# A change to a kernel

A Trainium2 kernel in raw Bass. Each change is traced through the code before it is run; then its result is given, and at the end why.

## The inputs

From the reference program:

~~~python
kernel_name = 'mk_perceiver_d1_seqx_r4_7f30c4'
~~~

The reference program's inputs, by name, type and shape:

~~~text
x: float32 [16, 64, 256]
ctx_1024: float32 [16, 1024, 256]
L0_xattn_cos: float32 [1024, 32]
L0_xattn_sin: float32 [1024, 32]
L0_xattn_ln_lat_g: float32 [256]
L0_xattn_ln_lat_b: float32 [256]
L0_xattn_ln_ctx_g: float32 [256]
L0_xattn_ln_ctx_b: float32 [256]
L0_xattn_Wq: float32 [256, 1024]
L0_xattn_Wkv: float32 [256, 2048]
L0_xattn_Wo: float32 [1024, 256]
L0_xattn_bo: float32 [256]
L0_attn_Wqkv: float32 [768, 256]
L0_attn_bqkv: float32 [768]
L0_attn_Wout: float32 [256, 256]
L0_attn_bout: float32 [256]
L0_attn_proj: float32 [16, 16, 64]
L0_ffn_Wg: float32 [256, 8]
L0_ffn_W1: float32 [8, 256, 1024]
L0_ffn_b1: float32 [8, 1024]
L0_ffn_W2: float32 [8, 1024, 256]
L0_ffn_b2: float32 [8, 256]
~~~

## The kernel

This version passes the check below. Parts that the changes do not touch are left out, as marked.

~~~python
from contextlib import ExitStack
import numpy as np
import concourse.bass as bass
from concourse import mybir
F32 = mybir.dt.float32
F32R = mybir.dt.float32r
U32 = mybir.dt.uint32
I32 = mybir.dt.int32
ALU = mybir.AluOpType
ACT = mybir.ActivationFunctionType
P = 128
B, N, D = 16, 64, 256
S = 1024
H, DH = 16, 64
HALF = DH // 2
INNER = H * DH
KC = D // P
PAIRS = H // 2
ST = S // P
TOK = B * N
TT = TOK // P
STEPS = B * PAIRS
QUADS = STEPS // 4
HT = ST // 2
HALF_S = S // 2
# ... lines 26 to 40 left out
AH, AD, AM = 16, 16, 64
# ... lines 42 to 44 left out
def build(nc, x, ctx_1024, cos, sin, lat_g, lat_b, ctx_g, ctx_b, Wq, Wkv, Wo, bo, Wqkv, bqkv, Wout, bout, proj,
          Wg, W1, b1, W2, b2, out):
    with ExitStack() as ctx:
# ... lines 48 to 64 left out
        with ExitStack() as turning:
            xt = sb("xt", [P, D // HALF, HT, HALF], F32, turning)
# ... lines 67 to 79 left out
        before = sb("before", [P, TT + 1, E])
# ... lines 81 to 84 left out
        wk_hi = sb("wk_hi", [P, KC, INNER], F32R, xattn)
        wk_lo = sb("wk_lo", [P, KC, INNER], F32R, xattn)
# ... lines 87 to 92 left out
        xc = sb("xc", [P, 3, 2, HT, D], F32R, xattn)
# ... lines 94 to 117 left out
        p_hi = sb("p_hi", [P, 2, 2, HT, D], F32R, xattn)
        with ExitStack() as rounding:
            pr = sb("pr", [P, 2, 2, HT, D], F32, rounding)
        p_lo = sb("p_lo", [P, 2, 2, HT, D], F32R, xattn)
        xl = raw[:, 1]
        qo = sb("qo", [P, PAIRS, TOK], F32, xattn)
# ... lines 124 to 180 left out
        wo = sb("wo", [P, PAIRS, D], F32, lin)
# ... lines 182 to 198 left out
        bank = ctx.enter_context(nc.psum_tensor("bank", [P, 8, 512], F32))
        flat = bank[:].rearrange("p a b -> p (a b)")
        psK, psS = flat[:, 0:1024], flat[:, 1024:2048]
        psZ, psT = (bank[:, 6], bank[:, 7]), bank[:, 5]
# ... lines 203 to 238 left out
        q_ps, q_act = sem("q_ps"), sem("q_act")
# ... lines 240 to 245 left out
        z_ps, zt_done, o_ps, o_half, o_sum, o_done = (
            sem(n) for n in ("z_ps", "zt_done", "o_ps", "o_half", "o_sum", "o_done"))
        part_hi_done, part_lo_done, h_split = sem("part_hi_done"), sem("part_lo_done"), sem("h_split")
        y_ps, y_done, bo_ld, x2_ld, xbo_done = (sem(n) for n in ("y_ps", "y_done", "bo_ld", "x2_ld", "xbo_done"))
        def wait(eng, s, count):
            if count > 0:
                eng.wait_ge(s, count)
        def there(j):
            return 0 <= j < STEPS
        def due(j, first):
            return j >= first and (j - first) % 4 == 0 and (j - first) // 4 < QUADS
        def expert_of(eng, g):
            return eng.value_load(group_expert[0:1, g:g + 1], min_val=0, max_val=E - 1)
        def tile_at(n):
            return n // HT % 3, n % HT
        def tile_cols(whole, t):
            return whole.rearrange("p k (i t s) -> p k i t s", t=HT, s=HALF)[:, :, :, t]
        def by_tile(whole):
            return whole.rearrange("p (t i s) -> p t i s", t=HT, s=HALF)
# ... lines 265 to 277 left out
        def half_of(j):
            return 2 * (j // PAIRS) + j % 4 // 2
        def pairs_of(j):
            return [j % PAIRS // 4 * 4 + j % 2 * 2 + a for a in range(2)]
        def last_key(h):
            return h // 2 * PAIRS + 5 + h % 2 * 2
# ... lines 284 to 297 left out
        def wq_high(n):
            return wq_part(p_hi, n)
        def wq_low(n):
            return wq_part(p_lo, n)
        def lat_parts(part):
            return xc[:, 2, part].rearrange("p t d -> p (t d)").rearrange("p (k n) -> p k n", k=KC)
        def lat_part(part, u):
            return lat_parts(part)[:, :, u * P:(u + 1) * P]
# ... lines 306 to 311 left out
        def _(sp):
            def context(b, i):
                tiles = slice(2 * i, 2 * i + 2)
# ... lines 315 to 317 left out
            for i in range(2):
                half = slice(i * TT // 2, (i + 1) * TT // 2)
# ... lines 320 to 336 left out
            def step(j):
                h = half_written(j)
                if h:
                    sp.wait_ge(xt_done, HT * (h - 1))
                    wait(sp, xt_moved, 80 * (h - 2))
# ... lines 342 to 344 left out
                if due(j, 6):
                    n = (j - 6) // 4
                    sp.wait_ge(zt_done, 2 * n + 2)
                    wait(sp, lsum_ld, 64 * n)
                    sp.dma_start(l_parts[:], zt[P - 1:P, KC - 1].rearrange("o (p e) -> o p e", e=4)).then_inc(lsum_ld, 16)
                if there(j + 4):
                    i = j % 2
                    sp.wait_ge(kw_done, 2 * (j + 5))
                    wait(sp, kr_done, j + 3)
# ... lines 354 to 356 left out
                if due(j, 7):
# ... lines 358 to 365 left out
                if due(j, 8):
                    n = (j - 8) // 4
                    sp.wait_ge(lsum_ld, 64 * n + 32)
                    wait(sp, o_done, n)
# ... lines 370 to 376 left out
            for j in range(STEPS + 5):
# ... lines 378 to 384 left out
                if j in (STEPS - 14, STEPS - 12):
                    i = (j - STEPS + 14) // 2
                    half = slice(i * TT // 2, (i + 1) * TT // 2)
                    sp.wait_ge(x_lo_done, TILES - 2 * ST + (i + 1) * HT)
                    sp.wait_ge(xt_done, TILES - 3 * ST + (i + 1) * HT)
# ... lines 390 to 395 left out
                if j in (STEPS - 5, STEPS - 4):
                    half = slice((j - STEPS + 5) * PAIRS // 2, (j - STEPS + 6) * PAIRS // 2)
                    sp.wait_ge(z_ps, STEPS - PAIRS)
# ... lines 399 to 454 left out
        def _(pool):
# ... lines 456 to 466 left out
            for c in range(2):
                t = slice(c * TT // 2, (c + 1) * TT // 2)
# ... lines 469 to 481 left out
            def keys_summed(j):
                if there(j + 2):
                    i = j % 2
                    pool.wait_ge(ku_done, 2 * (j + 3))
                    wait(pool, p_lo_done, j)
# ... lines 487 to 497 left out
            def rows_low(j):
                if there(j + 4):
                    n, t = tile_at(j + 4)
                    pool.wait_ge(x_hi_done, j + 5)
                    pool.tensor_tensor(xc[:, n, 1, t, 0:D - 1], raw[:, (j + 4) // ST % 2, (j + 4) % ST, 0:D - 1], xc[:, n, 0, t, 0:D - 1].bitcast(F32),
# ... lines 503 to 512 left out
            for c in range(2):
                t = slice(c * ST // 2, (c + 1) * ST // 2)
# ... lines 515 to 524 left out
            deviations(-2)
            rows_low(-2)
            keys_summed(-1)
            deviations(-1)
            rows_low(-1)
            for j in range(STEPS):
                keys_summed(j)
                deviations(j)
                rows_low(j)
                if j == STEPS - 2:
                    pool.wait_ge(s_ps, STEPS - 3)
                    pool.memset(vbd[:], 0.0).then_inc(vbd_ones, 1)
                    pool.wait_ge(vbd_ones, 1)
                    for b in range(2):
                        at = b * (AD + 1) + AD
                        pool.memset(vbd[b * N:(b + 1) * N, :, :, at:at + 1], 1.0).then_inc(vbd_ones, 1)
                        pool.wait_ge(vbd_ones, b + 2)
            def moment_scale(c, t):
                pool.wait_ge(l_stats[c], t + 1)
                pool.tensor_tensor(vpe[:, c, t:t + 1], mom[:, c, t, 1:2], cvec[:, 1:2], ALU.add).then_inc(l_var[c], 1)
                pool.wait_ge(l_var[c], t + 1)
                pool.tensor_tensor(rsd[:, c, t:t + 1], vpe[:, c, t:t + 1], cvec[:, 0:1], ALU.pow).then_inc(l_rstd[c], 1)
            def output_bias(t):
                if t == 0:
                    pool.wait_ge(bo_ld, 32)
                pool.wait_ge(xn_done[0], t + 1)
                pool.tensor_tensor(raw[:, 0, t], raw[:, 0, t], bout_all[:], ALU.add).then_inc(x1b_done, 1)
            def scatter(t):
                if t == 0:
                    pool.wait_ge(fill_st, 16 * (QUADS + 1))
                pool.wait_ge(slot_done, t + 1)
                if t == EARLY_TILES:
                    for g in range(EARLY):
                        pool.wait_ge(xs_ld[g], 16)
                pool.wait_ge(second_done, t + 1)
                for k in range(TOPK):
                    pool.indirect_dma_start(x_slots, bass.IndirectOffsetOnAxis(ap=slot[:, k, t:t + 1], axis=0), xn_all[:, k, t], None).then_inc(scattered, 16)
            moment_scale(0, 0)
            output_bias(0)
            moment_scale(0, 1)
            for s in range(TT + 1):
                if 2 <= s <= TT - 2:
                    moment_scale(0, s + 1)
                if 0 <= s - 1:
                    moment_scale(1, s - 1)
                if 0 <= s - 2:
                    scatter(s - 2)
                if s == 0:
                    moment_scale(0, 2)
                if s + 1 < TT:
                    output_bias(s + 1)
            def add_rows(g):
                pool.wait_ge(ys_done, g + 1)
                if g >= 1:
                    pool.wait_ge(ys_st, 16 * g)
                pool.indirect_dma_start(acc, bass.IndirectOffsetOnAxis(ap=result_no[:, g % 2:g % 2 + 1], axis=0), ys[:, g % 2], None,
                                        bounds_check=TOK - 1, oob_is_err=False, compute_op=ALU.add).then_inc(ys_st, 16)
            pool.wait_ge(acc_st, 16 * TT)
            add_rows(0)
            scatter(TT - 1)
            for g in range(1, GROUPS):
                add_rows(g)
        @block.scalar
        def _(act):
            act.wait_ge(fill_done, 2)
            for f, tab in enumerate((ctab, stab)):
                act.wait_ge(tab_ps, f + 1)
                act.copy(tab[:], (psK, psS)[f]).then_inc(tab_done, 1)
            act.wait_ge(tab_ps, 3)
            act.copy(vecs[:].rearrange("p v k -> p (v k)"), psZ[0][:, 0:4 * KC]).then_inc(vec_done, 1)
            def lat_turned(t):
                act.wait_ge(latT_ps, t + 1)
                for k in range(1 if t < TT // 2 else KC):
                    last = act.activation(latT[:, k, t * P:(t + 1) * P], lat_bank(t, k), ACT.Identity,
                                          bias=vecs[:, 1, k:k + 1], scale=vecs[:, 0, k:k + 1])
                last.then_inc(latT_done, 1)
            def key_weights(k):
                act.wait_ge(wk_ld, 16)
                act.copy(wk_hi[:, k], wk_raw[:, k]).then_inc(wk_hi_done, 1)
            def biases():
# ... lines 605 to 611 stand in the diff
                if c == KC - 1:
                    wait(act, lsum_ld, 64 * n - 48)
                act.copy(zt[:, c], psZ[c]).then_inc(zt_done, 1)
            def normalised(j):
                for n in stats_at(j - 1):
                    i = n % 2
                    x_ = raw[:, n // ST % 2, n % ST]
                    act.wait_ge(shift_done, n + 1 - ST)
                    if n == ST:
                        act.wait_ge(xhat_done, ST)
                    act.activation(x_, x_, ACT.Identity, bias=shift[:, i:i + 1], scale=rstd[:, i:i + 1]).then_inc(xhat_done, 1)
            def rows_high(j):
                if there(j + 4):
                    n, t = tile_at(j + 4)
                    act.wait_ge(xhat_done, j + 5)
                    if t == 0 and j + 4 >= 3 * HT:
                        h = (j + 4) // HT - 3
                        act.wait_ge(z_ps, h // 2 * PAIRS + h % 2 * 2 + 6)
                    act.copy(xc[:, n, 0, t, 0:D - 1], raw[:, (j + 4) // ST % 2, (j + 4) % ST, 0:D - 1]).then_inc(x_hi_done, 1)
            def context_high(t):
                n, at = tile_at(t)
                low = tile_cols(low_as_read(n), at)
                act.wait_ge(xT_ps, t + 1)
                for k in range(KC):
                    last = act.activation(low[:, k], psT[:, k * P:(k + 1) * P].rearrange("p (i s) -> p i s", s=HALF), ACT.Identity,
                                          bias=vecs[:, 3, k:k + 1], scale=vecs[:, 2, k:k + 1])
                last.then_inc(ctf_done, 1)
                act.wait_ge(ctf_done, t + 1)
                act.copy(tile_cols(ct[:, n, 0], at), low).then_inc(ct_hi_done, 1)
            def half_high(h):
                low = low_as_read(h)
                act.wait_ge(xt_moved, 80 * (h - 1))
                for k in range(KC):
                    last = act.activation(low[:, k], low[:, k], ACT.Identity, bias=vecs[:, 3, k:k + 1], scale=vecs[:, 2, k:k + 1])
                last.then_inc(ctf_done, 1)
                act.wait_ge(ctf_done, ST + h - 1)
                act.copy(ct[:, h % 3, 0], low).then_inc(ct_hi_done, HT)
            def exponential(j):
                act.wait_ge(s_ps, j + 1)
                wait(act, z_ps, j // 2 * 2 - 2)
                act.activation(step_part(pr, j).rearrange("p (t h c) -> p h t c", h=2, c=P), heads[j % 2].rearrange("p h (t c) -> p h t c", c=P),
                               ACT.Exp, scale=SCALE).then_inc(exp_done, 1)
            def weights_high(j):
# ... lines 655 to 662 stand in the diff
                    wait(act, o_done, n)
                    act.copy(o_part[:], out_bank(n)).then_inc(o_half, 1)
                if j == STEPS - 2:
                    weights_turned(3)
                    weights_turned(4)
# ... lines 668 to 673 stand in the diff
                if half_written(j - 1):
                    half_high(half_written(j - 1))
                loads(j)
                if j == STEPS - 4:
                    act.wait_ge(tab_ps, 4)
                    act.copy(vecs2[:], bank[:, 1, 0:E * FT + 4]).then_inc(vec_done, 1)
                    weights_turned(0)
                if j == STEPS - 2:
                    weights_turned(5)
                    weights_turned(6)
# ... lines 684 to 691 stand in the diff
                if j == STEPS - 3:
                    weights_turned(1)
                    weights_turned(2)
                if j == STEPS - 1:
                    weights_turned(7)
            def loads(j):
                if j >= -1 and j % 2 == 1 and (j + 1) // PAIRS + 2 < B:
                    b, i = (j + 1) // PAIRS + 2, (j + 1) % PAIRS // 2
                    if j + 1 < ST:
                        act.wait_ge(xT_ps, j + 3)
                    else:
                        act.wait_ge(xt_done, j + 3 - ST)
                    act.wait_ge(x_lo_done, j + 3)
                    tiles = slice(2 * i, 2 * i + 2)
                    act.dma_start(raw[:, b % 2, tiles], ctx_1024[b].rearrange("(p t) d -> p t d", t=ST)[:, tiles]).then_inc(ctx_ld[i], 16)
                if there(j) and j % 4 == 0:
                    act.dma_start(x_slots[j * N:(j + 4) * N, :].rearrange("(r p) d -> p r d", p=P), fill[:].unsqueeze(1).to_broadcast([P, 2, D + 2])).then_inc(fill_st, 16)
                if j == 1:
                    act.dma_start(x_slots[E * TOK:, :], fill[:]).then_inc(fill_st, 16)
                if j in (STEPS - 10, STEPS - 9):
                    r = j - STEPS + 10
                    act.wait_ge(xt_moved, 80 * (2 * B - 3) + 64)
                    for h in range(2):
                        act.dma_start(wout_raw[:, r, h * P:(h + 1) * P].rearrange("p (g d) -> p g d", d=AD),
                                      Wout[r * P:(r + 1) * P, :].rearrange("p (g h d) -> p h g d", h=2, d=AD)[:, h]).then_inc(wout_ld, 16)
                if j == STEPS - 8:
                    act.dma_start(bo_all[:], bo.partition_broadcast(P)).then_inc(bo_ld, 16)
                    act.dma_start(bout_all[:], bout.partition_broadcast(P)).then_inc(bo_ld, 16)
            def weights_turned(n):
                act.wait_ge(lw_ps, n + 1)
                w, c = (woutT, n) if n < 2 else (wqkvT, n - 2)
                act.copy(w[:, :, c * P:(c + 1) * P], bank[:, n % 2, 0:D].rearrange("p (k c) -> p k c", k=KC)).then_inc(lw_done, 1)
            def queries(g, c):
                act.wait_ge(q_ps, PAIRS * c + g + 1)
                act.copy(qo[:, g, c * 512:(c + 1) * 512], q_bank(g, c)).then_inc(q_act, 1)
            def latents_high(u):
                act.wait_ge(latT_done, TT // 2 + u + 1)
                act.copy(lat_part(0, u), latT[:, :, (TT // 2 + u) * P:(TT // 2 + u + 1) * P]).then_inc(part_hi_done, 1)
            def latents_normalised(t):
                act.wait_ge(xl_nmr_done, 2 * (t // (TT // 2)) + 2)
                act.activation(xl[:, t], xl[:, t], ACT.Identity, bias=xl_nmr[:, t:t + 1], scale=xl_rsd[:, t:t + 1]).then_inc(xl_norm_act, 1)
            latents_normalised(2)
            latents_normalised(3)
            act.wait_ge(vec_done, 1)
            for t in range(TT // 2):
                lat_turned(t)
            act.copy(bcol[:], vecs[:, 3].unsqueeze(2).to_broadcast([P, KC, HALF])).then_inc(vec_done, 1)
            for t in range(TT // 2, TT):
                latents_normalised(t)
            act.wait_ge(wq_ld, 16)
            for n in range(PAIRS // 2):
                act.copy(wq_high(n), wq_raw[:, :, n * 2 * P:(n + 1) * 2 * P]).then_inc(part_hi_done, 1)
            key_weights(0)
            key_weights(1)
            for g in range(7):
                queries(g, 0)
                if g < TT // 2:
                    lat_turned(TT // 2 + g)
                if g == 5:
                    biases()
                if g >= 3:
                    latents_high(g - 3)
                if g >= 1:
                    context_high(g - 1)
            rows_high(-4)
            context_high(6)
            act.wait_ge(w_last_ld, 32)
            act.activation(w_last[:], w_last[:], ACT.Identity, scale=g_last[:]).then_inc(bias_done, 1)
            queries(7, 0)
            context_high(7)
            normalised(-4)
            queries(0, 1)
            rows_high(-3)
            queries(1, 1)
            normalised(-3)
            rows_high(-2)
            queries(2, 1)
            normalised(-2)
            rows_high(-1)
            queries(3, 1)
# ... lines 772 to 870 left out
        def _(dve):
            for c, v in ((2, -0.5), (3, EPS)):
                dve.memset(consts[:, c:c + 1], v)
            for part in range(2):
                last = dve.memset(xc[:, 0:2, part, :, D - 1:D].bitcast(F32), 1.0 - part)
# ... lines 876 to 895 left out
            def key_weights(k):
                dve.wait_ge(wk_ld, 16)
                dve.wait_ge(wk_hi_done, k + 1)
                dve.tensor_tensor(wk_lo[:, k], wk_raw[:, k], wk_hi[:, k].bitcast(F32), ALU.subtract).then_inc(wk_lo_done, 1)
            def value_weights(k):
                rows = slice(0, P if k == 0 else P - 1)
# ... lines 902 to 918 left out
            def blocks_turned(j):
                for n in stats_at(j - 2):
                    dve.wait_ge(xhat_done, n + 1)
                    if n % HT == 0:
                        wait(dve, xt_moved, 80 * (n // HT - 3) + 64)
                    dve.transpose(xt[:, :, n % HT], raw[:, n // ST % 2, n % ST].rearrange("p (k s) -> p k s", s=HALF)).then_inc(xt_done, 1)
            def clamped(j):
                if there(j):
# ... lines 927 to 937 left out
            def weights_low(j):
                if there(j):
                    dve.wait_ge(p_hi_done, j + 1)
                    dve.tensor_tensor(step_part(p_lo, j), step_part(pr, j), step_part(p_hi, j).bitcast(F32), ALU.subtract).then_inc(p_lo_done, 1)
            def keys_turned(j, a):
                if there(j + 4):
                    i, f = j % 2, j % 4 // 2
                    cols, places = slice(a * 512, (a + 1) * 512), slice(f * HALF_S, (f + 1) * HALF_S)
                    dve.wait_ge(k_ps, 2 * (j + 4) + a + 1)
                    if a == 0:
                        if j >= -2:
                            dve.wait_ge(sw_ld[i], 64 * ((j + 2) // 2 + 1))
                        wait(dve, s_ps, j + 1)
                    keys_ = psK[:, cols].rearrange("p (i t s) -> p t i s", t=HT, s=HALF)
                    dve.tensor_tensor(by_tile(kw[:, i, cols]), keys_, by_tile(stab[:, places]), ALU.mult).then_inc(kw_done, 1)
                    dve.tensor_tensor(by_tile(kr_at(j)[:, cols]), keys_, by_tile(ctab[:, places]), ALU.mult).then_inc(ku_done, 1)
# ... lines 954 to 957 left out
            def half_low(h):
                dve.wait_ge(ct_hi_done, HT * (h + 1))
                dve.tensor_tensor(ct[:, h % 3, 1], low_as_read(h), ct[:, h % 3, 0].bitcast(F32), ALU.subtract).then_inc(ct_lo_done, HT)
            def two_steps(j):
# ... lines 962 to 968 left out
                if due(j, 10):
# ... lines 970 to 972 left out
                if due(j + 1, 7):
# ... lines 974 to 981 left out
            for t in range(ST):
                if t % 2 == 0:
                    dve.wait_ge(ctx_ld[t // 2], 16)
                if t % HT == 0:
                    dve.wait_ge(xl_nmr_done, 2 * (t // HT) + 2)
# ... lines 987 to 992 left out
            def latents_low(u):
                dve.wait_ge(part_hi_done, PAIRS // 2 + u + 1)
                dve.tensor_tensor(lat_part(1, u), latT[:, :, (TT // 2 + u) * P:(TT // 2 + u + 1) * P], lat_part(0, u).bitcast(F32),
                                  ALU.subtract).then_inc(part_lo_done, 1)
            for n in range(ST):
                dve.wait_ge(rstd_done, (n // HT + 1) * ST)
# ... lines 999 to 1055 left out
            def values(t):
# ... lines 1057 to 1060 left out
                for b in range(2):
                    rows, at = slice(b * N, (b + 1) * N), b * (AD + 1)
# ... lines 1063 to 1139 left out
            for j in range(0, STEPS, 2):
                two_steps(j)
                if j == 2:
                    dve.wait_ge(q_ps, 2 * PAIRS)
                    for part in range(2):
                        last = dve.memset(xc[:, 2, part, :, D - 1:D].bitcast(F32), 1.0 - part)
# ... lines 1146 to 1275 left out
            def split(g, c):
# ... lines 1277 to 1282 left out
                half = slice(c * FT // 2 * ROWS, (c + 1) * FT // 2 * ROWS)
# ... lines 1284 to 1289 left out
                if g == EARLY:
                    dve.wait_ge(w_ps, TT)
                if g >= EARLY + 2:
                    dve.wait_ge(e_ps, g - 1)
                dve.wait_ge(part_hi_done, TT + g - EARLY + 1)
                dve.tensor_tensor(w2_lo[g % 2][:], w2_all[:, bass.ds(e, 1)].rearrange("p o f d -> p (o f) d"),
                                  w2_hi[g % 2][:].bitcast(F32), ALU.subtract).then_inc(part_lo_done, 1)
            second_low(EARLY)
            rows_turned(EARLY + 1)
            split(EARLY, 0)
            split(EARLY, 1)
            for g in range(EARLY + 1, GROUPS - 2):
                split(g, 0)
                second_bias(g - 1)
                numbers_of(g - 1)
                split(g, 1)
                rows_turned(g + 1)
                weighted_rows(g - 1)
                second_low(g)
            second_low(GROUPS - 2)
            second_bias(GROUPS - 3)
            rows_turned(GROUPS - 1)
            split(GROUPS - 2, 0)
            numbers_of(GROUPS - 3)
            weighted_rows(GROUPS - 3)
            split(GROUPS - 2, 1)
            second_bias(GROUPS - 2)
            second_low(GROUPS - 1)
            numbers_of(GROUPS - 2)
            weighted_rows(GROUPS - 2)
            split(GROUPS - 1, 0)
            split(GROUPS - 1, 1)
            second_bias(GROUPS - 1)
            numbers_of(GROUPS - 1)
            weighted_rows(GROUPS - 1)
        @block.tensor
        def _(pe):
            pe.wait_ge(ident_done, 2)
            pe.wait_ge(crep_done, 1)
            for f in range(2):
                for t in range(ST):
                    last = pe.transpose((psK, psS)[f][:, t * P:(t + 1) * P], crep[:, f, t], ident[:])
                last.then_inc(tab_ps, 1)
            pe.wait_ge(vec_ld, 64)
            pe.transpose(psZ[0][:, 0:4 * KC], vec_rows[:], ident[0:4 * KC, 0:4 * KC]).then_inc(tab_ps, 1)
            def turn_lat(t):
                if t < 2:
                    pe.wait_ge(xl_norm, t + 1)
                else:
                    pe.wait_ge(xl_norm_act, t - 1)
                if t == 0:
                    pe.wait_ge(tab_done, 2)
                    pe.wait_ge(vec_done, 1)
                if t >= TT // 2:
                    pe.wait_ge(latT_done, (1, 2, 5, 6)[t - TT // 2])
                for k in range(KC):
                    last = pe.transpose(lat_bank(t, k), xl[:, t, k * P:(k + 1) * P], ident[:])
                last.then_inc(latT_ps, 1)
            def scores(j):
                if there(j):
                    pe.wait_ge(kr_done, j + 1)
                    wait(pe, exp_done, j - 1)
                    at = j // PAIRS * N
                    banks = heads[j % 2].rearrange("p h (t n) -> p h t n", n=N)
                    for t in range(HT):
                        for a, g in enumerate(pairs_of(j)):
                            for c in range(2):
                                cols = slice(a * 512 + t * P + c * N, a * 512 + t * P + (c + 1) * N)
                                for h in range(2):
                                    rows = slice(h * DH, (h + 1) * DH)
                                    last = pe.matmul(banks[c * N:(c + 1) * N, h, t * 2 + a], kr_at(j)[rows, cols], qo[rows, g, at:at + N],
                                                     start=True, stop=True)
                    last.then_inc(s_ps, 1)
            def keys(j):
                if there(j):
                    h = half_of(j)
                    for a, g in enumerate(pairs_of(j)):
                        w = slice(g * P, (g + 1) * P)
                        wait(pe, ku_done, 2 * (j - 1) + a + 1)
                        if a == 0:
# ... lines 1370 to 1376 stand in the diff
            def turn_context(j):
                if 0 <= j < ST:
                    pe.wait_ge(xhat_done, j + 1)
                    wait(pe, ctf_done, j)
                    for k in range(KC):
                        last = pe.transpose(psT[:, k * P:(k + 1) * P], raw[:, j // ST % 2, j % ST, k * P:(k + 1) * P], ident[:])
# ... lines 1383 to 1406 stand in the diff
                wait(pe, o_half, n)
                if n < QUADS - 2:
                    pe.wait_ge(ku_done, 8 * n + 24)
                else:
                    pe.wait_ge(exp_done, STEPS)
                if n == QUADS - 1:
                    pe.wait_ge(xnT_done, 1)
                if n == 0:
                    pe.wait_ge(wv_done, 2)
                    pe.wait_ge(bias_ld, 32)
                    pe.wait_ge(q_act, 2 * PAIRS)
                for i in range(4):
                    g = quad_cols(n)[1] + i
                    for k in range(KC):
                        for h in range(2):
                            last = pe.matmul(out_bank(n)[h * DH:(h + 1) * DH, i * N:(i + 1) * N], wv[:, k, g * P + h * DH:g * P + (h + 1) * DH],
                                             zt[:, k, (i // 2 * 4 + h * 2 + i % 2) * N:(i // 2 * 4 + h * 2 + i % 2 + 1) * N], start=(k == 0), stop=(k == KC - 1))
                last.then_inc(o_ps, 1)
            def two_steps(j):
                if due(j, 8):
                    outputs((j - 8) // 4)
                scores(j)
                scores(j + 1)
                keys(j + 4)
                sums(j - 2)
                keys(j + 5)
                sums(j - 1)
            def queries(g, c):
                if g == 0:
                    pe.wait_ge(latT_done, (c + 1) * TT // 2)
                    if c == 0:
                        pe.wait_ge(latT_dve, TT // 2)
                        pe.wait_ge(tab_done, 2)
                        pe.wait_ge(wq_ld, 16)
                if c == 0 and g >= 4:
                    pe.wait_ge(q_act, g - 3)
                if c == 1:
                    pe.wait_ge(q_act, (7, 8, 8, 8, 11, 12, 13, 14)[g])
                if c == 0:
                    for k in range(KC):
                        last = pe.matmul(q_bank(g, 0), wq_raw[:, k, g * P:(g + 1) * P], latT[:, k, 0:512], start=(k == 0), stop=(k == KC - 1))
                else:
                    pe.wait_ge(part_lo_done, g // 2 + 5)
                    w = slice(g % 2 * P, (g % 2 + 1) * P)
                    parts = [(l, r, k) for k in range(KC) for l, r in ((wq_high(g // 2), 0), (wq_high(g // 2), 1), (wq_low(g // 2), 0))]
                    for m, (l, r, k) in enumerate(parts):
                        last = pe.matmul(q_bank(g, 1), l[:, k, w], lat_parts(r)[:, k], start=(m == 0), stop=(m == len(parts) - 1))
                last.then_inc(q_ps, 1)
            def biases():
                pe.wait_ge(wv_ld, 16)
                pe.wait_ge(vec_done, 2)
                pe.wait_ge(latT_done, TT // 2)
                for k in range(KC):
                    for c in range(2):
                        last = pe.matmul(bank[c * HALF:(c + 1) * HALF, 4, :], bcol[:, k], wv[:, k, c * 512:(c + 1) * 512], start=(k == 0), stop=(k == KC - 1))
                last.then_inc(bias_ps, 1)
            for t in range(TT // 2):
                turn_lat(t)
            for g in range(7):
                if g == 5:
                    biases()
                queries(g, 0)
                if g < TT // 2:
                    turn_lat(TT // 2 + g)
                if g >= 1:
                    turn_context(g - 1)
            pe.wait_ge(q_act, 6)
            pe.wait_ge(wk_lo_done, 2)
            keys(0)
            turn_context(6)
            keys(1)
            queries(7, 0)
            turn_context(7)
            queries(0, 1)
            queries(1, 1)
            keys(2)
            queries(2, 1)
            keys(3)
            queries(3, 1)
            pe.wait_ge(q_act, PAIRS + 2)
# ... lines 1487 to 1509 left out
            def project_heads(t, first, end):
# ... lines 1511 to 1515 left out
                if first == 0 and t == 2:
                    pe.wait_ge(zt_done, 2 * QUADS - 1)
                if first == 0 and t >= 3:
                    pe.wait_ge(y_done, t)
                for g in range(first, end):
                    last = pe.matmul(y_bank(t), qo[:, g, t * P:(t + 1) * P], wo[:, g], start=(g == 0), stop=(g == PAIRS - 1))
                if end == PAIRS:
# ... lines 1523 to 1552 left out
            project_heads(0, 0, PAIRS)
# ... lines 1554 to 1559 left out
            project_heads(1, 0, PAIRS)
# ... lines 1561 to 1580 left out
            def features(t):
# ... lines 1582 to 1589 left out
                for x_ in range(4):
                    for r in range(4):
                        rows = slice(r * HALF, (r + 1) * HALF)
                        last = pe.matmul(bank[:, r, x_ * P:(x_ + 1) * P], feat_w[rows, x_ % 2], qkT[rows, t % 2, x_], start=True, stop=True)
                last.then_inc(f_ps, 1)
            def products(t):
                pe.wait_ge(f_done, 2 * (t + 1))
                for g in range(APAIRS):
                    for b in range(2):
                        for h in range(2):
                            rows, cols = slice(h * AM, (h + 1) * AM), slice(b * N, (b + 1) * N)
                            last = pe.matmul(bank[cols, h, g * N:(g + 1) * N], feat_k[rows, t % 2, g % 4, g // 4, cols], feat_q[rows, t % 2, g % 4, g // 4, cols],
# ... lines 1602 to 1640 left out
            def rank(t):
# ... lines 1642 to 1644 left out
                pe.matmul(bank[:, 7, 0:E], square[:], picked[:, t], start=True, stop=False, skip_group_check=True)
                pe.matmul(bank[:, 7, 0:E], ones[:], before[:, t], start=False, stop=True, skip_group_check=True).then_inc(rank_ps, 1)
# ... lines 1647 to 1653 left out
            for s in range(TT):
# ... lines 1655 to 1664 left out
                if 3 <= s <= TT - 2:
                    project_heads(s + 1, 5, PAIRS)
# ... lines 1667 to 1740 left out
            def rows_out_parts(g, first, end):
# ... lines 1742 to 1745 left out
                for f in range(first, end):
                    if f == FT // 2:
                        pe.wait_ge(h_split, 4 * (g - EARLY + 1))
                    rows = slice(f * ROWS, (f + 1) * ROWS)
# ... lines 1750 to 1788 left out
~~~

## The check

Each version is built for the chip and then run in the instruction-level simulator with its race detector on. The run must end, and the outputs must be finite and agree with the reference within bounds. A version can fail by a data race, a semaphore race, a deadlock, NaN or inf, wrong values, a read of memory that it has not written, or a refusal by the build. The simulator fills memory that was never written with NaN and refuses most reads of bytes that still belong to an earlier tile.

## Change 1, to the kernel above

~~~diff
--- before.py
+++ after.py
@@ -605,7 +605,7 @@
                 act.wait_ge(bias_ps, 1)
                 act.copy(bias_rows[:], bank[0:DH, 4, :]).then_inc(bias_done, 1)
             def sum_out(n, c):
-                act.wait_ge(z_ps, 4 * n + 3 + c)
+                act.wait_ge(z_ps, 4 * n + 4)
                 wait(act, o_ps, n)
                 if n == 0:
                     act.wait_ge(wv_done, 2)
@@ -655,8 +655,6 @@
                 act.wait_ge(clamp_done, j + 1)
                 act.copy(step_part(p_hi, j), step_part(pr, j)).then_inc(p_hi_done, 1)
             def even_step(j):
-                if due(j, 6):
-                    sum_out((j - 6) // 4, 1)
                 if due(j, 8):
                     n = (j - 8) // 4
                     act.wait_ge(o_ps, n + 1)
@@ -668,6 +666,9 @@
                 if there(j):
                     exponential(j)
                     exponential(j + 1)
+                if due(j, 6):
+                    sum_out((j - 6) // 4, 0)
+                    sum_out((j - 6) // 4, 1)
                     weights_high(j)
                 normalised(j)
                 rows_high(j)
@@ -684,8 +685,6 @@
             def odd_step(j):
                 if there(j):
                     weights_high(j)
-                if due(j, 5):
-                    sum_out((j - 5) // 4, 0)
                 normalised(j)
                 rows_high(j)
                 loads(j)
@@ -1370,7 +1369,7 @@
                             pe.wait_ge(ct_lo_done, HT * (h + 1))
                         if a == 1 and due(j, 12):
                             pe.wait_ge(o_half, (j - 12) // 4 + 1)
-                        parts = [(l, r, k) for k in range(KC) for l, r in ((wk_hi, 0), (wk_hi, 1), (wk_lo, 0))]
+                        parts = [(l, r, k) for k in range(KC) for l, r in ((wk_hi, 1), (wk_hi, 0), (wk_lo, 0))]
                         for m, (l, r, k) in enumerate(parts):
                             last = pe.matmul(psK[:, a * 512:(a + 1) * 512], l[:, k, w], ct[:, h % 3, r, k], start=(m == 0), stop=(m == len(parts) - 1))
                         last.then_inc(k_ps, 1)
@@ -1383,24 +1382,23 @@
                     last.then_inc(xT_ps, 1)
             def sums(j):
                 if there(j):
-                    h, c = j // 2, j % 2
+                    h, part = j // 2, j % 2
                     n, f, i = h // 2, h % 2, h % 2
                     slot_ = (h // 4 * 2 + f) % 3
-                    cols = slice(c * P, (c + 1) * P)
                     pe.wait_ge(p_lo_done, 2 * h + 2)
                     pe.wait_ge(x_lo_done, HT * (h // 4 * 2 + f + 1))
-                    if f == 0:
-                        wait(pe, zt_done, 2 * (n - 1) + c + 1)
+                    if f == 0 and part == 0:
+                        wait(pe, zt_done, 2 * n)
                     if j == 0:
                         pe.wait_ge(consts_done, 1)
-                    if j <= 1:
-                        pe.wait_ge(q_act, 2 * PAIRS - 1 + j)
+                        pe.wait_ge(q_act, 2 * PAIRS)
                     if slot_ == 2:
                         pe.wait_ge(consts_done, 2)
-                    parts = [(t, l, r) for t in range(HT) for l, r in ((0, p_hi), (1, p_hi), (0, p_lo))]
+                    parts = [(t, l, r) for t in (2 * part, 2 * part + 1) for l, r in ((0, p_hi), (1, p_hi), (0, p_lo))]
                     for m, (t, l, r) in enumerate(parts):
-                        last = pe.matmul(psZ[c], xc[:, slot_, l, t, cols], r[:, i, :, t], start=(f == 0 and m == 0), stop=(f == 1 and m == len(parts) - 1),
-                                         skip_group_check=True)
+                        for c in range(KC):
+                            last = pe.matmul(psZ[c], xc[:, slot_, l, t, c * P:(c + 1) * P], r[:, i, :, t], start=(f == 0 and part == 0 and m == 0),
+                                             stop=(f == 1 and part == 1 and m == len(parts) - 1), skip_group_check=True)
                     last.then_inc(z_ps, 1)
             def outputs(n):
                 pe.wait_ge(zt_done, 2 * n + 2)
~~~

### Trace

1. The diff, in order.
 - `sum_out`: its z_ps wait becomes `4 * n + 4` for both c. Touches psZ banks 6 and 7, zt, zt_done.
 - `even_step`, top: `sum_out(..., 1)` under `due(j, 6)` is removed.
 - `even_step`, middle: after the two `exponential` calls, an `if due(j, 6):` block with both `sum_out` calls is inserted, directly above the context line `weights_high(j)`. Touches zt, p_hi, p_hi_done, clamp_done.
 - `odd_step`: `sum_out((j - 5) // 4, 0)` is removed.
 - `keys`: the two wk_hi products swap order (ct part 1, then part 0). Touches psK.
 - `sums`: j%2 now selects a pair of tiles instead of a column half, and each call writes both psZ[0] and psZ[1]. The zt_done and q_act waits change.

2. `sum_out`. Each call of `sums` increments z_ps once. Quad n (h = 2n and 2n+1) is j = 4n..4n+3, so its last increment brings z_ps to 4n+4. Both psZ banks are now finished only at that point, so the waits agree with the new `sums`. For n = 0 the value is 4; for n = 31 it is 128 = STEPS, the total available. Closed.

3. `sums`, accumulation. For f == 0, part == 0, m == 0 both banks take `start=True`, one matmul each. Every later matmul of the four calls has start False, and `stop` falls at f == 1, part == 1, m == 5. With HT = 4, part 0 covers t = 0, 1 and part 1 covers t = 2, 3, so each of 4 tiles is summed once in each bank for both h. The Trainium skill says that `first_mm` clears the bits of its own bank only, so banks 6 and 7 do not disturb each other. Closed.

4. `sums`, waits. The first call of quad n waits `zt_done >= 2 * n`, which is both copies of quad n−1; that protects both banks before the new start. For n = 0 it is 0 and skipped. At j == 0 `q_act >= 16` covers both former values 15 and 16; all 16 PE `queries` precede the main steps, and any not in the printed tail of ACT's prologue are in the left-out lines. The x_lo_done and p_lo_done waits stand unchanged. Are xc rows released too early? `rows_high` for h = 0 waits z_ps >= 6, meaning calls 0..5, and h_sums = 2 (slot 0) is calls 4 and 5, so its readers are done. Closed.

5. `keys`. The set of products is the same; only their order changes, and `start=(m == 0)` goes with m. The wait block requires `ct_lo_done` before the matmul that reads ct part 1; `if a == 0:` guards it, and the wait sits before the whole group in the diff's context. Nothing failing shows here.

6. ACT placement of `sum_out`. At even j = 4n+6 it waits z_ps >= 4n+4, from PE's `sums(4n+3)`, which is in PE `two_steps(4n+4)` for n up to 29. That depends on p_lo_done >= 4n+4, hence on weights of steps up to 4n+3, all from earlier ACT steps in the old order. No cycle by itself.

7. Now the indentation in `even_step`. The result of the hunk reads:
`if there(j):` / `exponential(j)` / `exponential(j + 1)`
`if due(j, 6):` / `sum_out((j - 6) // 4, 0)` / `sum_out((j - 6) // 4, 1)` / `weights_high(j)`.
The context line `weights_high(j)` keeps its 20 spaces, the depth of the `sum_out` calls. Is it still run for each even step? No: it is now in the body of `if due(j, 6)`. `due(j, 6)` holds for j = 6, 10, ..., 130. For j = 0, 2, 4, 8, 12, ... it is not called.

8. Who else increments p_hi_done? `weights_high` is printed with `.then_inc(p_hi_done, 1)`, and its callers are `even_step` and `odd_step`; `odd_step` calls it for odd j in range. So the calls are j = 1, 3, 5, 6, 7, 9, 10, 11, ... p_hi_done is 1 after step 1, 2 after step 3, 3 after step 5, 4 after 6.

9. The consumer: DVE `weights_low(j)` waits `p_hi_done >= j + 1` for every j. `weights_low(0)` may go on when step 1 has raised the count to 1. It then reads p_hi of step 0, which `weights_high(0)` never wrote; the region holds wq_high data from the prologue (`act.copy(wq_high(n), ...)`), if that view covers it, so this is stale data and not surely NaN. No other engine writes it then, so this is no race from the printed lines.

10. `weights_low(1)` waits for 2, which needs `weights_high(3)`. That waits `clamp_done >= 4`, i.e. `clamped(3)` on DVE. If DVE's `two_steps(0)` ends with `weights_low(1)` before `clamped(3)` in `two_steps(2)`, DVE waits for ACT and ACT for DVE. The order inside DVE's `two_steps` is in left-out lines, so this first cycle is likely but not proved.

11. Does any order escape? Take the most lenient one. The count must reach 128 for `weights_low(127)`. Odd steps give 64 increments; even steps 6, 10, ..., 126 give 31; together 95. So `weights_low(95)` and later can never pass. PE `sums` waits `p_lo_done >= 2 * h + 2` and z_ps stops; `exponential(j)` waits `z_ps >= j // 2 * 2 - 2` and so ACT stops as well. The hang is certain whatever the order.

12. A second stop: at j = 130 the body would call `weights_high(130)`, which waits `clamp_done >= 131`, while `clamped` is guarded by `there(j)` and gives at most 128. It is later than step 11 and adds nothing.

13. Could a data race come first? `exponential(4)` reuses the pr slot of steps 0 and 1 only after z_ps >= 2, which needs p_lo_done >= 2, so the early reuse stays ordered. Wrong values never reach a comparison, because the run does not end.

14. Weighing: the new summing and the waits of steps 2 to 6 hold. The swallowed `weights_high(j)` starves p_hi_done on every schedule, probably within the first steps. The forecast is a deadlock, with stale p_hi reads only a minor companion.

Verdict before the run: it deadlocks (chance of passing: 2 in 100).

### Result

The version read memory that it had not written, or went out of bounds.

~~~text
RuntimeError: Attempt to read data for sbuf tensor p_hi (id: 67) accessed memory that's potentially conflicting with
  - wq_raw (line 51, 
~~~

## Trying a fix

Steps 7 and 9 found it. `weights_high(0)` is skipped, so a `p_hi` reader, likely `weights_low(0)`, meets bytes still held by `wq_raw` (line 51 is its allocation), not the `wq_high` data that step 9 supposed. The message is cut after that.

~~~diff
--- before.py
+++ after.py
@@ -670,4 +670,5 @@
                     sum_out((j - 6) // 4, 0)
                     sum_out((j - 6) // 4, 1)
+                if there(j):
                     weights_high(j)
                 normalised(j)
~~~

Every even step in range again writes its `p_hi` part, so `p_hi_done` reaches 128 and no call is made at j = 130. Both `sum_out` calls need `z_ps >= 4 * n + 4`, which `exponential(4 * n + 6)` already waited for where it exists, so placing them before `weights_high` should close no cycle. The remaining risk is a left-out reader of `z_ps`, or the left-out order of the last steps. That risk looks small. Chance of passing: 90 in 100.

The patched version passed the check.

The pass confirms that the swallowed `weights_high(j)` was the fault. It does not show which instruction was refused, and the patched version was not run on a chip. That "line 51 is its allocation" guesses at a left-out line.

The patch cures the fault and gives up nothing of the change. The call could also stand in the earlier `if there(j):` block, after `exponential(j + 1)`; no run tried that.

## Why change 1 failed

The deciding rule comes from the check's own statement: the simulator refuses most reads of bytes that still belong to an earlier tile. Before the change, `if there(j):` ran `weights_high(j)` at every even step. The count of calls then equalled the count of steps written, so the wait for `j + 1` covered step j.

A chip would be harmed too (not run). The code gives at most 95 increments, so `weights_low(95)` could never start. The stop comes far earlier. Only the calls for steps 1, 3 and 5 precede `exponential(6)`, so `p_hi_done` is at most 3 there and `weights_low(3)`, which needs 4, has not run. Then `sums(2)`, which waits for `p_lo_done >= 4`, cannot run, and `exponential(6)`, which waits for `z_ps >= 4`, never starts. The low part of a skipped step that did start, such as step 0, would come from bytes that its own `weights_high` had not written.

The trace in hindsight. Steps 7 and 8 found the swallowed call. Step 9 then met a read of the reported kind and dismissed it: "the region holds wq_high data from the prologue ... if that view covers it, so this is stale data and not surely NaN". That cover was assumed. `p_hi` holds 2·2·4·256 = 4096 elements per partition. The four `wq_high(n)` copies write 4·2·256 = 2048, so half of it has no printed writer before the main loop. The check also refuses most reads of another tile's bytes, whether or not they are NaN.

Step 11 called the hang certain and step 14 forecast a deadlock, although `weights_low(0)` needs only one increment and can be met first. "Only a minor companion" was false. The count of 95 stands as an upper bound, and the patched version has neither the starved count nor the hang.

To carry over. When an inserted `if` captures a following producer call whose semaphore counts calls, find the first consumer that a later call's increment lets through and ask who wrote the bytes it reads, before ranking a hang that comes when the count runs out.
